# A change to a kernel

A Trainium2 kernel in raw Bass. Each change is traced through the code before it is run; then its result is given, and at the end why.

## The inputs

The reference program's inputs, by name, type and shape:

~~~text
x: float32 [8, 256, 256]
ctx_768: float32 [8, 120, 192]
L0_xattn_W_proj: float32 [192, 256]
L0_xattn_b_proj: float32 [256]
L0_xattn_g_state: float32 [256]
L0_xattn_beta_state: float32 [256]
L0_xattn_g_input: float32 [256]
L0_xattn_beta_input: float32 [256]
L0_xattn_g_out: float32 [256]
L0_xattn_beta_out: float32 [256]
L0_xattn_W_u: float32 [512, 256]
L0_xattn_b_u: float32 [256]
L0_xattn_W_r: float32 [512, 256]
L0_xattn_b_r: float32 [256]
L0_xattn_W_n: float32 [512, 256]
L0_xattn_b_n: float32 [256]
L1_xattn_ln1_g: float32 [256]
L1_xattn_ln1_b: float32 [256]
L1_xattn_a1_Wq: float32 [256, 1024]
L1_xattn_a1_Wk: float32 [256, 1024]
L1_xattn_a1_Wv: float32 [256, 1024]
L1_xattn_a1_Wo: float32 [1024, 256]
L1_xattn_a1_bo: float32 [256]
L1_xattn_ln2_g: float32 [256]
L1_xattn_ln2_b: float32 [256]
L1_xattn_a2_Wq: float32 [256, 1024]
L1_xattn_a2_Wk: float32 [192, 1024]
L1_xattn_a2_Wv: float32 [192, 1024]
L1_xattn_a2_Wo: float32 [1024, 256]
L1_xattn_a2_bo: float32 [256]
L1_xattn_ln3_g: float32 [256]
L1_xattn_ln3_b: float32 [256]
L1_xattn_ff_Wp: float32 [256, 2048]
L1_xattn_ff_bp: float32 [2048]
L1_xattn_ff_Wo: float32 [1024, 256]
L1_xattn_ff_bo: float32 [256]
~~~

## The kernel

This version passes the check below. Parts that the changes do not touch are left out, as marked.

~~~python
from collections import namedtuple
from contextlib import ExitStack
import concourse.bass as bass
from concourse import mybir
F32 = mybir.dt.float32
F32R = mybir.dt.float32r
ALU = mybir.AluOpType
ACT = mybir.ActivationFunctionType
AX = mybir.AxisListType
B, S, D = 8, 256, 256
SC, DC = 120, 192
HEADS, DH = 16, 64
PAIRS = HEADS // 2
FF = 1024
KT = D // 128
NT = S // 128
# ... lines 17 to 22 left out
VW = 2 * DH
# ... lines 24 to 46 left out
A1W, A2W = "L1_xattn_a1_W", "L1_xattn_a2_W"
# ... lines 48 to 60 left out
UNITS = [FIRST] + [whole(0, c, c * CH) for c in range(1, 4)] \
    + [columns(A1W + "q", 0), columns(A1W + "k", 0), columns(A1W + "q", 1), columns(A1W + "k", 1)] \
    + [columns(A1W + "v", 0), columns(A1W + "v", 1), whole(1, 6, 2048), whole(1, 7, 3072)] \
    + [columns(A2W + "v", 0), columns(A2W + "k", 0), columns(A2W + "q", 0), columns(A2W + "k", 1),
       columns(A2W + "q", 1), columns(A2W + "v", 1), whole(2, 6, 2048), whole(2, 7, 3072)] \
    + [whole(3, c, 4096 + c * CH) for c in range(4)] + [whole(3, 4, 0), whole(3, 5, 1024)]
Phase = namedtuple("Phase", "n cols gamma beta bias wo")
A1 = Phase(1, S, "L1_xattn_ln1_g", "L1_xattn_ln1_b", "L1_xattn_a1_bo", "L1_xattn_a1_Wo")
A2 = Phase(2, SC, "L1_xattn_ln2_g", "L1_xattn_ln2_b", "L1_xattn_a2_bo", "L1_xattn_a2_Wo")
FFN = Phase(3, 0, "L1_xattn_ln3_g", "L1_xattn_ln3_b", "L1_xattn_ff_bo", "L1_xattn_ff_Wo")
# ... lines 71 to 84 stand in the diff
    return 4 * B + 2 * (b - B) + c + 1
def values_until(b, g):
    return value_product(b, g // 4 + (2 if b < B else 0))
def build(nc, x, ctx_p, weights, params, rows, ident_in, x1_dram, x2_dram, x3_dram, out):
    es = ExitStack()
    with es:
        def sb(name, shape, dt=F32, where=es):
            return where.enter_context(nc.sbuf_tensor(name, shape, dt))
# ... lines 93 to 128 left out
        with ExitStack() as l0:
# ... lines 130 to 157 left out
            cand = sb("l0_cand", [128, KT, L0T * 128], where=l0)
            rb0 = sb("l0_rows_bc", [128, 3, D], where=l0)
# ... lines 160 to 186 stand in the diff
            xhat = sb("xhat", [128, NT, D], where=l1)
            hf = xhat
            hh = sb("hT_hi", [128, 2, KT, S], F32R, where=l1)
            hl = sb("hT_lo", [128, 2, KT, S], F32R, where=l1)
            mv1 = sb("mean_var_h", [128, NT, 2], where=l1)
            st61 = sb("bn6_h", [128, NT, 6], where=l1)
# ... lines 193 to 198 stand in the diff
            fl = qkl[:, :, 0, :]
        bank = [es.enter_context(nc.psum_tensor(f"bank{i}", [128, 512], F32)) for i in range(8)]
# ... lines 201 to 204 left out
        zeros_ready = sem("zeros_ready")
        zeros_step = sem("zeros_step")
# ... lines 207 to 209 left out
        z = {n: sem("l0_" + n) for n in (
            "x_in0", "x_in1", "c_in0", "c_in1", "rows_in", "xT", "cT", "xT_full", "xT_hi", "xT_split", "cT_hi", "cT_split", "stats",
# ... lines 212 to 228 left out
        def wcols(name, kt, lo_col, n):
            a = AT[name] + kt * NCOL[name] + lo_col
            return WH[:, a:a + n], WL[:, a:a + n]
# ... lines 232 to 242 left out
        def unit_of(buf, n):
            u = UNITS[n]
            part = buf[:, u.at:u.at + u.width].rearrange("p (a n) -> p a n", a=2)
            return part[:, :, u.half * HALF:(u.half + 1) * HALF]
        def weights_hi(act, n):
            act.wait_ge(staged[n % STAGES], staged_until(n))
            src, dst = stage[:, n % STAGES, :].rearrange("p (a n) -> p a n", a=2), unit_of(WH, n)
            if UNITS[n].scaled:
                nc.scalar.mul(dst, src, DH ** -0.5).then_inc(w_hi_ready, 1)
            else:
                nc.scalar.copy(dst, src).then_inc(w_hi_ready, 1)
        def weights_lo(dve, n):
# ... lines 255 to 257 left out
            if UNITS[n].scaled:
                nc.vector.scalar_tensor_tensor(out=dst, in0=src, scalar=DH ** -0.5, in1=hi,
                                               op0=ALU.mult, op1=ALU.subtract).then_inc(w_ready, 1)
            else:
                nc.vector.tensor_tensor(dst, src, hi, ALU.subtract).then_inc(w_ready, 1)
# ... lines 263 to 269 stand in the diff
            return v_bank(b, c)[0:v_rows(b), :].rearrange("p (g e d) -> p g e d", g=4, e=2)
        def v_dst(b, c, low):
            part = vv[0:v_rows(b), c // 2, c % 2 * 4 * 2 * VW:(c % 2 + 1) * 4 * 2 * VW]
            part = part.rearrange("p (g s d) -> p g s d", g=4, s=4)
            return part[:, :, 1:3, :] if low else part[:, :, 0:4:3, :]
# ... lines 275 to 277 left out
            return bank[4][:, :].rearrange("p (k n) -> p k n", k=KT)[:, :, 0:L0B * SC]
# ... lines 279 to 287 stand in the diff
            return bank[3 if c == 1 or b == B else 7]
        def k_src(b, c, e):
            return k_bank(b, c)[e * DH:(e + 1) * DH, 0:4 * SC].rearrange("p (g n) -> p g n", g=4)
        def k_dst(buf, c, e):
            return buf[e * DH:(e + 1) * DH, 4 * c:4 * c + 4, e * SC:(e + 1) * SC]
        def q_bank(b, c):
            return bank[7 if c == 0 and b == B else 3]
        def q_src(b, c):
            return q_bank(b, c)[:, :].rearrange("p (g n) -> p g n", g=2)
# ... lines 297 to 304 left out
        def pT_both(G):
            return bank[4 + G % 2][0:SC, :].rearrange("p (e n) -> p e n", e=2)
# ... lines 307 to 312 left out
        def apart(engine):
            engine.sem_inc(passed, 1)
        block = es.enter_context(nc.Block())
        @block.sync
        def _(sp):
            for a in (z, y):
                sp.sem_inc(a["stored"], 16)
# ... lines 320 to 375 left out
            def spread_sums(G):
# ... lines 377 to 381 left out
                for e in range(2):
                    sp.dma_start(rT[e * DH:(e + 1) * DH, G % DEEP, :],
                                 sums_dram[G % DEEP, e:e + 1, :].partition_broadcast(DH)).then_inc(y[f"rT{G % 2}"], 16)
# ... lines 385 to 393 left out
            for G in range(STEPS):
                b, i = divmod(G, PAIRS)
# ... lines 396 to 402 left out
                if i == 3 and b >= 1:
# ... lines 404 to 410 stand in the diff
                if b == B - 1 and 2 <= i < 6:
# ... lines 412 to 424 left out
        def _(pool):
# ... lines 426 to 481 left out
            def split_o(G):
                pool.wait_ge(y["o_sum"], G + 1)
                pool.wait_ge(*spread_until(G))
                if G >= 1:
                    pool.wait_ge(y["o_lo"], G)
# ... lines 487 to 491 left out
                nc.gpsimd.tensor_tensor(oh[:, G % PAIRS, :], on[:, :], ones[:, :], ALU.mult).then_inc(y["o_hi"], 1)
                pool.wait_ge(y["o_hi"], G + 1)
                nc.gpsimd.tensor_tensor(ol[:, G % PAIRS, :], on[:, :], oh[:, G % PAIRS, :].bitcast(F32),
                                        ALU.subtract).then_inc(y["o_lo"], 1)
            def zero_keys(c, read):
                pool.wait_ge(y["scores"], read)
                pool.wait_ge(y["o_lo"], read - 1)
                for n, k_ in enumerate((kdh, kdl)):
                    nc.gpsimd.memset(k_[0:DH, 4 * c:4 * c + 4, SC:2 * SC].bitcast(F32), 0.0).then_inc(zeros_step, 1)
                    pool.wait_ge(zeros_step, 4 * c + 2 * n + 1)
# ... lines 502 to 507 stand in the diff
                    zero_keys(0, G)
                if b == B and i == 0:
                    zero_keys(1, G)
                if i == 0:
                    inverse_std(b + 1)
                if i == 3:
# ... lines 514 to 519 stand in the diff
            state_scale(0)
            full_xT(0)
# ... lines 522 to 537 left out
        def _(act):
# ... lines 539 to 542 left out
            def hi_xT(it):
# ... lines 544 to 546 left out
                for kt in range(KT):
                    nc.scalar.copy(xTh[:, kt, :], bank[(5, 0)[kt]][:, :]).then_inc(z["xT_hi"], 1)
            def hi_context(it):
                act.wait_ge(z["cT"], it + 1)
                nc.scalar.copy(cTh[:, :, :], first_c()).then_inc(z["cT_hi"], 1)
# ... lines 552 to 557 left out
            def hi_tokens(it):
                act.wait_ge(z["tok_full"], it + 1)
                nc.scalar.copy(tkh[:, :, :], tkf[:, :, :]).then_inc(z["tok_hi"], 1)
# ... lines 561 to 566 left out
            def hi_pT(it):
                act.wait_ge(z["pT"], it + 1)
                nc.scalar.copy(pTh0[:, :], bank[2][0:SC, :]).then_inc(z["pT_hi"], 1)
            def state_gains(it):
# ... lines 571 to 575 left out
                for kt in range(KT):
                    act.wait_ge(z["ps_full"], KT * it + kt + 1)
                    nc.scalar.copy(psh[:, kt, :], psf[:, kt, :]).then_inc(z["ps_hi"], 1)
            def routed_gains(it):
# ... lines 580 to 584 left out
                for kt in range(KT):
                    act.wait_ge(z["in_full"], KT * it + kt + 1)
                    nc.scalar.copy(inh[:, kt, :], inf[:, kt, :]).then_inc(z["in_hi"], 1)
# ... lines 588 to 658 left out
            def prepare(b):
                act.wait_ge(y["h_full"], (b + 1) * KT)
                nc.scalar.copy(hh[:, b % 2, :, :], hf[:, :, :]).then_inc(y["h_hi"], 1)
            def round_context(b):
                act.wait_ge(y["cT"], b - B + 1)
                nc.scalar.copy(c_hi(b)[:, :, :], c_src(b)).then_inc(y["cT_hi"], 1)
            def softmax_pair(G):
                cols = cols_of(G)
                for e in range(2):
                    act.wait_ge(y["negmax"], 2 * G + e + 1)
                    for t in range(NT):
                        last = nc.scalar.activation(p[:, G % 2, e, t * cols:(t + 1) * cols],
# ... lines 671 to 674 left out
            def round_pT(G):
                if cols_of(G) == S:
                    for e in range(2):
                        act.wait_ge(y["pT"], 2 * G + e + 1)
                        nc.scalar.copy(pTh[:, G % 2, e, :], bank[4 + e][:, :]).then_inc(y["pT_hi"], 1)
                else:
                    act.wait_ge(y["pT"], 2 * G + 2)
                    nc.scalar.copy(pTh[0:SC, G % 2, :, 0:S], pT_both(G)).then_inc(y["pT_hi"], 2)
            def copy_low_values(G):
                act.wait_ge(y["o"], G + 1)
                if G >= 2:
                    act.wait_ge(y["o_sum"], G - 1)
                nc.scalar.copy(ob[0:DH, G % 2, :], o_bank(G)[DH:128, 0:S])
                nc.scalar.copy(ob[DH:128, G % 2, :], o_bank(G)[0:DH, S:2 * S]).then_inc(y["o_low"], 1)
            def round_self(b, g):
                act.wait_ge(y["qk"], products_until(b, g))
                nc.scalar.copy(qkh[:, g, :, :], qk_src(b, g)).then_inc(y["qk_hi"], 1)
            def round_keys(b, c):
                act.wait_ge(y["qk"], key_product(b, c))
# ... lines 694 to 699 stand in the diff
            def round_values(b, c):
                act.wait_ge(y["v"], value_product(b, c))
                nc.scalar.copy(v_dst(b, c, False), v_src(b, c)).then_inc(y["v_hi"], 1)
            def step_self(G):
                b, i = divmod(G, PAIRS)
                turn = b == B - 1
                if i == 4:
                    round_values(b, 1)
                if i == 5:
                    round_values(b, 3)
                if i == 6:
                    if turn:
                        round_queries(B, 0)
                    else:
                        round_values(b + 1, 0)
# ... lines 715 to 726 left out
                elif i == 6:
                    round_queries(B, 1)
# ... lines 729 to 736 left out
                if turn and i == 7:
                    round_context(B + 1)
# ... lines 739 to 746 stand in the diff
                round_pT(G)
                if G + 1 < STEPS:
# ... lines 749 to 768 stand in the diff
                for j in range(FF // 128):
# ... lines 770 to 782 left out
            def round_f(it, j):
# ... lines 784 to 786 left out
                nc.scalar.copy(fh[:, j, :], fu[:, j % 2, :]).then_inc(y["f_hi"], 1)
# ... lines 788 to 820 left out
        def _(dve):
# ... lines 822 to 832 left out
            def normalise(dst, src, stat, inv, n, done):
                for t in range(n):
                    nc.vector.tensor_scalar(dst(t), src(t), stat[:, t, 0:1], inv[:, t:t + 1],
                                            ALU.subtract, ALU.mult).then_inc(done, 1)
# ... lines 837 to 862 left out
            def lo_context(it):
                dve.wait_ge(z["cT_hi"], it + 1)
                nc.vector.tensor_tensor(cTl[:, :], first_c()[:, 0, :], cTh[:, 0, :].bitcast(F32), ALU.subtract)
                nc.vector.tensor_tensor(cTh[RC:2 * RC, 1, :], first_c()[RC:2 * RC, 1, :],
                                        cTh[RC:2 * RC, 1, :].bitcast(F32), ALU.subtract).then_inc(z["cT_split"], 1)
# ... lines 868 to 881 left out
            def lo_tokens(it):
                dve.wait_ge(z["tok_hi"], it + 1)
                nc.vector.tensor_tensor(tkl[:, :, :], tkf[:, :, :], tkh[:, :, :].bitcast(F32),
                                        ALU.subtract).then_inc(z["tok_split"], 1)
# ... lines 886 to 891 left out
            def lo_pT(it):
                dve.wait_ge(z["pT_hi"], it + 1)
                nc.vector.tensor_tensor(pTl0[:, :], bank[2][0:SC, :], pTh0[:, :].bitcast(F32),
                                        ALU.subtract).then_inc(z["pT_split"], 1)
# ... lines 896 to 930 left out
            def lo_reset(it):
                for m in range(KT):
                    dve.wait_ge(z["rps_hi"], it * KT + m + 1)
                    nc.vector.scalar_tensor_tensor(out=rpl[:, m, :], in0=tr[:, m, :], scalar=0.5,
                                                   in1=rph[:, m, :].bitcast(F32), op0=ALU.mult,
                                                   op1=ALU.subtract).then_inc(z["rps_split"], 1)
# ... lines 937 to 1007 left out
            def prepare_full(b, bk):
                dve.wait_ge(y["hT"], b + 1)
                for kt in range(KT):
                    nc.vector.tensor_scalar(hf[:, kt, :], bank[bk][:, kt * S:(kt + 1) * S],
                                            pcol(phase_of(b).gamma, kt), pcol(phase_of(b).beta, kt), ALU.mult, ALU.add
                                            ).then_inc(y["h_full"], 1)
            def prepare_lo(b):
                dve.wait_ge(y["h_hi"], b + 1)
                nc.vector.tensor_tensor(hl[:, b % 2, :, :], hf[:, :, :], hh[:, b % 2, :, :].bitcast(F32),
                                        ALU.subtract).then_inc(y["h_split"], 1)
            def context_low(b):
                dve.wait_ge(y["cT_hi"], b - B + 1)
                nc.vector.tensor_tensor(c_lo(b)[:, :], c_src(b)[:, 0, :], c_hi(b)[:, 0, :].bitcast(F32), ALU.subtract)
                nc.vector.tensor_tensor(c_hi(b)[RC:2 * RC, 1, :], c_src(b)[RC:2 * RC, 1, :],
                                        c_hi(b)[RC:2 * RC, 1, :].bitcast(F32), ALU.subtract).then_inc(y["cT_lo"], 1)
# ... lines 1023 to 1042 left out
            def pT_low(G):
                if cols_of(G) == S:
                    for e in range(2):
                        dve.wait_ge(y["pT_hi"], 2 * G + e + 1)
                        nc.vector.tensor_tensor(pTl[:, G % 2, e, :], bank[4 + e][:, :],
                                                pTh[:, G % 2, e, :].bitcast(F32),
                                                ALU.subtract).then_inc(y["pT_lo"], 1)
                else:
                    dve.wait_ge(y["pT_hi"], 2 * G + 2)
                    nc.vector.tensor_tensor(pTl[0:SC, G % 2, :, 0:S], pT_both(G),
                                            pTh[0:SC, G % 2, :, 0:S].bitcast(F32),
                                            ALU.subtract).then_inc(y["pT_lo"], 2)
            def add_low_values(G):
                dve.wait_ge(y["o_low"], G + 1)
                if G >= DEEP:
                    dve.wait_ge(y["o_norm"], G - DEEP + 1)
                nc.vector.tensor_tensor(of[0:DH, G % DEEP, :], o_bank(G)[0:DH, 0:S], ob[0:DH, G % 2, :],
                                        ALU.add)
                nc.vector.tensor_tensor(of[DH:128, G % DEEP, :], o_bank(G)[DH:128, S:2 * S], ob[DH:128, G % 2, :],
# ... lines 1062 to 1075 left out
            def self_low(b, g):
                dve.wait_ge(y["qk_hi"], products_until(b, g))
                nc.vector.tensor_tensor(qkl[:, g, :, :], qk_src(b, g), qkh[:, g, :, :].bitcast(F32),
                                        ALU.subtract).then_inc(y["qk_lo"], 1)
            def keys_low(b, c):
                dve.wait_ge(y["qk_hi"], key_product(b, c))
                for e in range(2):
# ... lines 1083 to 1088 stand in the diff
                                        qkh[:, 2 * c:2 * c + 2, 0, :].bitcast(F32),
                                        ALU.subtract).then_inc(y["qk_lo"], 1)
            def values_low(b, c):
                dve.wait_ge(y["v_hi"], value_product(b, c))
                nc.vector.tensor_tensor(v_dst(b, c, True), v_src(b, c), v_dst(b, c, False).bitcast(F32),
                                        ALU.subtract).then_inc(y["v_lo"], 1)
            def step_self(G):
                b, i = divmod(G, PAIRS)
# ... lines 1097 to 1139 left out
            def step_cross(G):
                b, i = divmod(G, PAIRS)
                more = b + 1 < 2 * B
                inverse_sums(G)
                if G + 1 < STEPS:
                    row_max(G + 1)
                if i == 2:
# ... lines 1147 to 1154 stand in the diff
                pT_low(G)
                if i == 0:
                    prepare_stats(b + 1)
                if i == 1:
# ... lines 1159 to 1177 stand in the diff
                nc.vector.tensor_tensor(fl[:, j, :], fu[:, j % 2, :], fh[:, j, :].bitcast(F32),
                                        ALU.subtract).then_inc(y["f_lo"], 1)
# ... lines 1180 to 1242 left out
        def _(pe):
# ... lines 1244 to 1254 left out
            def context_product(dst, w, x, weights_stay):
                (wh0, wl0), (wh1, wl1), (xh0, xl0, x1) = *w, x
                pairs = ((wh0, xh0), (wh0, xl0), (wl0, xh0), (wh1, x1), (wl1, x1))
                for i, (a, c) in enumerate(pairs):
                    last = nc.tensor.matmul(dst, *((a, c) if weights_stay else (c, a)), start=(i == 0), stop=(i == 4))
                return last
# ... lines 1261 to 1293 left out
            def first_scores(it):
# ... lines 1295 to 1298 left out
                for t in range(L0T):
                    tt, cc = slice(t * 128, (t + 1) * 128), slice(t // NT * SC, (t // NT + 1) * SC)
# ... lines 1301 to 1309 left out
            def first_routed(it):
# ... lines 1311 to 1316 left out
                for t in range(L0T):
                    tt = slice(t * 128, (t + 1) * 128)
# ... lines 1319 to 1412 left out
            def last_group():
# ... lines 1414 to 1421 left out
                pe.wait_ge(y["h_full"], KT)
# ... lines 1423 to 1433 left out
                last.then_inc(y["hT"], 1)
# ... lines 1435 to 1441 stand in the diff
                last.then_inc(y["cT"], 1)
            def scores(G):
                b, g = divmod(G, PAIRS)
# ... lines 1445 to 1450 left out
                    pe.wait_ge(y["exp"], max(STEPS, 2 * G - 2))
# ... lines 1452 to 1457 stand in the diff
                        for n, (lhs, rhs) in enumerate(((qkh, qkh), (qkh, qkl), (qkl, qkh))):
                            for e in range(2):
                                pr = slice(e * DH, (e + 1) * DH)
                                last = nc.tensor.matmul(score_bank(G, e)[:, t * S:(t + 1) * S],
                                                        lhs[pr, g, 0, tt], rhs[pr, g, 1, :],
# ... lines 1463 to 1469 stand in the diff
                    for e in range(2):
                        pe.wait_ge(y["exp"], 2 * G + e + 1)
                        if G == 0 and e == 0:
                            pe.wait_ge(y["v_lo"], value_product(0, 0))
                        if G == 0 and e == 1:
                            pe.wait_ge(y["qk_lo"], products_until(0, 2))
                        if G >= 1:
                            pe.wait_ge(y["pT_lo"], 2 * G + e - 1)
# ... lines 1478 to 1483 left out
                else:
                    pe.wait_ge(y["pT_lo"], 2 * G - 1 if G == STEPS // 2 else 2 * G - 2)
                    for e in range(2):
                        pe.wait_ge(y["exp"], 2 * G + e + 1)
                        for t in range(NT):
                            last = nc.tensor.transpose(pT_both(G)[:, e, t * 128:(t + 1) * 128],
                                                       p[:, G % 2, e, t * SC:(t + 1) * SC], ident[:, :])
                    last.then_inc(y["pT"], 2)
            def weighted_values(G):
                b, g = divmod(G, PAIRS)
                cols = cols_of(G)
                r, tiles = min(cols, 128), NT if cols == S else 1
                if G == 0:
                    pe.wait_ge(z["ohat"], NI)
                if G >= 1:
                    pe.wait_ge(y["o_sum"], G if G < STEPS // 2 else G - 1)
                pe.wait_ge(y["pT_lo"], 2 * G + 2)
                pe.wait_ge(y["v_lo"], values_until(b, g))
                for e in range(2):
                    dst = o_bank(G)[:, e * S:(e + 1) * S]
                    for j in range(tiles):
                        vs = vv[0:r, j, (2 * g + e) * VW:(2 * g + e + 1) * VW]
                        pc = slice(j * S, (j + 1) * S)
                        nc.tensor.matmul(dst, vs, pTh[0:r, G % 2, e, pc], start=(j == 0), stop=False)
                        last = nc.tensor.matmul(dst, vs, pTl[0:r, G % 2, e, pc], start=False, stop=(j == tiles - 1))
                last.then_inc(y["o"], 1)
            def project_out(b, first, last_g):
                if first == 0:
                    if b == 2 * B - 1:
                        pe.wait_ge(y["h_full"], KT * (b + 2))
                    else:
                        pe.wait_ge(y["v_lo"], values_until(b + 1, 0))
                    if b % B == 0:
                        pe.wait_ge(w_ready, 12 if b == 0 else 20)
                for g in range(first, last_g):
                    pe.wait_ge(y["o_lo"], b * PAIRS + g + 1)
                    for t in range(NT):
                        tt = slice(t * 128, (t + 1) * 128)
                        wh, wl = wcols(phase_of(b).wo, g, 0, D)
# ... lines 1523 to 1531 left out
            def project_self(b, g):
# ... lines 1533 to 1537 left out
                elif b == 0 and g == 3:
                    pe.wait_ge(y["v_lo"], value_product(0, 2))
                else:
                    pe.wait_ge(y["qk_lo"], PAIRS * b + g)
# ... lines 1542 to 1545 left out
                last.then_inc(y["qk"], 1)
            def project_values(b, c):
                if b == 0 and c == 0:
                    pe.wait_ge(y["cT_lo"], 1)
                elif b == 0 and c == 2:
                    pe.wait_ge(z["ohat"], LAST)
                else:
                    pe.wait_ge(y["v_lo"], value_product(b, c) - 1)
                if b < B:
                    pe.wait_ge(y["h_full"], KT * ((b + 2) if c in (1, 3) else (b + 1)))
                    pe.wait_ge(y["h_split"], b + 1)
                    if b == 0 and c < 2:
                        pe.wait_ge(w_ready, 9 + c)
                    tt = slice(c // 2 * 128, (c // 2 + 1) * 128)
# ... lines 1560 to 1567 stand in the diff
                dst = v_bank(b, c)[0:v_rows(b), :]
                if b < B:
                    last = product(dst, list(zip(left, w)))
                else:
                    last = context_product(dst, w, (c_hi(b)[:, 0, :], c_lo(b)[:, :], c_hi(b)[:, 1, :]), False)
                last.then_inc(y["v"], 1)
            def project_keys(b, c):
                pe.wait_ge(y["cT_lo"], b - B + (2 if c == 1 and b + 1 < 2 * B else 1))
                if c == 1 or b == B:
                    pe.wait_ge(y["qk_lo"], key_product(b, c) - 1)
                if b == B:
                    pe.wait_ge(w_ready, (14, 16)[c])
                for g in range(4):
                    last = context_product(k_bank(b, c)[:, g * SC:(g + 1) * SC],
# ... lines 1582 to 1591 stand in the diff
                    pe.wait_ge(w_ready, (15, 0, 17)[c])
                h = hidden(b)
                for g in range(2):
                    last = product(q_bank(b, c)[:, g * S:(g + 1) * S],
                                   [(wcols(A2W + "q", kt, (2 * c + g) * 128, 128), h[kt]) for kt in range(KT)])
                last.then_inc(y["qk"], 1)
            def step_self(G):
                b, i = divmod(G, PAIRS)
# ... lines 1600 to 1624 left out
                if i == 5:
                    if turn:
                        project_queries(B, 0)
                    else:
                        project_values(b + 1, 0)
                if i == 6:
                    project_values(b + 1, 0 if turn else 2)
# ... lines 1632 to 1635 left out
            def step_cross(G):
                b, i = divmod(G, PAIRS)
                more = b + 1 < 2 * B
                if G + 1 < STEPS:
# ... lines 1640 to 1653 stand in the diff
                    project_out(b - 1, 6, 8)
# ... lines 1655 to 1664 stand in the diff
                if i == 6:
# ... lines 1666 to 1696 left out
            def down(it, j):
                pe.wait_ge(y["f_lo"], it * 8 + j + 1)
                for t in range(NT):
                    tt = slice(t * 128, (t + 1) * 128)
# ... lines 1701 to 1738 left out
def kernel(**inputs):
# ... lines 1740 to 1745 left out
    def tiles(w):
        k, n = w.shape
        kt = -(-k // 128)
# ... lines 1749 to 1752 left out
    for ws, n in zip(WSETS, WCHUNKS):
        packed = _np.zeros((128, n * CH), f32)
        at = 0
# ... lines 1756 to 1776 left out
~~~

## The check

Each version is built for the chip and then run in the instruction-level simulator with its race detector on. The run must end, and the outputs must be finite and agree with the reference within bounds. A version can fail by a data race, a semaphore race, a deadlock, NaN or inf, wrong values, a read of memory that it has not written, or a refusal by the build. The simulator fills memory that was never written with NaN and refuses most reads of bytes that still belong to an earlier tile.

## Change 1, to the kernel above

~~~diff
--- before.py
+++ after.py
@@ -71,14 +71,25 @@
 STEPS = 2 * B * PAIRS
 def phase_of(b):
     return (A1, A2, FFN)[b // B]
+def cross_order():
+    order = [("k", B, 0), ("q", B, 0), ("q", B, 1), ("k", B, 1), ("q", B, 2), ("q", B, 3)]
+    order += [("k", B + 1, 0), ("q", B + 1, 0), ("q", B + 1, 1), ("k", B + 1, 1), ("q", B + 1, 2), ("q", B + 1, 3)]
+    for b in range(B + 2, 2 * B, 2):
+        order += [(w, b, c) for c in range(4) for w in "kq"] + [("q", b + 1, c) for c in range(4)]
+    return {what: PAIRS * B + n + 1 for n, what in enumerate(order)}
+CROSS = cross_order()
+def two_batches(b):
+    return b >= B + 2
+def key_product(b, c):
+    return CROSS["k", b, c]
+def query_product(b, c):
+    return CROSS["q", b, c]
 def products_until(b, g):
     if b < B:
         return PAIRS * b + g + 1
-    return PAIRS * B + 6 * (b - B) + (2, 2, 3, 3, 5, 5, 6, 6)[g]
-def key_product(b, c):
-    return PAIRS * B + 6 * (b - B) + (1, 4)[c]
-def query_product(b, c):
-    return PAIRS * B + 6 * (b - B) + (2, 3, 5, 6)[c]
+    if two_batches(b):
+        return max(key_product(b - b % 2, g // 2), query_product(b, g // 2))
+    return max(key_product(b, g // 4), query_product(b, g // 2))
 def value_product(b, c):
     if b < B:
         return 4 * b + (1, 3, 2, 4)[c]
@@ -160,27 +171,27 @@
             x1o = sb("l0_out", [128, L0T, D], where=l0)
         with ExitStack() as l1:
             cin = sb("ctx_in", [SC, D], where=l1)
-            ch = sb("cT_hi", [128, KT, SC], F32R, where=l1)
-            cl = sb("cT_lo", [128, SC], F32R, where=l1)
+            ch = sb("cT_hi", [128, KT, 2, SC], F32R, where=l1)
+            cl = sb("cT_lo", [128, 2, SC], F32R, where=l1)
             xb = sb("x_plus_bias", [128, 2, NT, D], where=l1)
             negmax = sb("negmax", [128, 2, NT, 2], where=l1)
             expsum = sb("expsum", [128, 2, NT, 2], where=l1)
             rs = sb("rsum", [128, 2, NT * 2], where=l1)
             ones = sb("ones", [128, S], where=l1)
-            qkh = sb("qkT_hi", [128, PAIRS, 2, S], F32R, where=l1)
-            qkl = sb("qkT_lo", [128, PAIRS, 2, S], F32R, where=l1)
-            vv = sb("v_hi_lo", [128, NT, HEADS * VW], F32R, where=l1)
-            p = sb("p", [128, 2, 2, NT * S], where=l1)
-            pTh = sb("pT_hi", [128, 2, 2, NT * S], F32R, where=l1)
-            pTl = sb("pT_lo", [128, 2, 2, NT * S], F32R, where=l1)
+            with ExitStack() as named:
+                qkh = sb("qkT_hi", [128, PAIRS, 2, S], F32R, where=named)
+                qkl = sb("qkT_lo", [128, PAIRS, 2, S], F32R, where=named)
+                vv = sb("v_hi_lo", [128, NT, HEADS * VW], F32R, where=named)
+                p = sb("p", [128, 2, 2, NT * S], where=named)
+                pTh = sb("pT_hi", [128, 2, 2, NT * S], F32R, where=named)
+                pTl = sb("pT_lo", [128, 2, 2, NT * S], F32R, where=named)
+            keys = sb("keys", [128, 9 * PAIRS * S], F32R, where=l1)
             rT = sb("rsumT", [128, DEEP, S], where=l1)
             of = sb("oT", [128, DEEP, S], where=l1)
             ob = sb("oT_low_values", [128, 2, S], where=l1)
             on = sb("oT_scaled", [128, S], where=l1)
             oh = sb("oT_hi", [128, PAIRS, S], F32R, where=l1)
             ol = sb("oT_lo", [128, PAIRS, S], F32R, where=l1)
-            ch2 = sb("cT_hi2", [128, KT, SC], F32R, where=l1)
-            cl2 = sb("cT_lo2", [128, SC], F32R, where=l1)
             sb("below_x_in", [128, 152], where=l1)
             xo = sb("x_out", [128, NT, D], where=l1)
             xin = sb("x_in", [128, NT, D], where=l1)
@@ -193,6 +204,9 @@
             rstd1 = sb("rstd_h", [128, NT], where=l1)
             kdh = qkh[:, :, 1, 0:2 * SC]
             kdl = qkl[:, :, 1, 0:2 * SC]
+            kh_at, kl_at = (S, 7 * PAIRS * S + S), (2 * PAIRS * S + S, 5 * PAIRS * S + S)
+            kdh2, kdl2 = (keys[:, a - S:a - S + 2 * PAIRS * S].rearrange("p (g s n) -> p g s n", g=PAIRS, s=2)[:, :, 1, 0:2 * SC]
+                          for a in (kh_at[1], kl_at[1]))
             gl = p[:, 0, 0, :].rearrange("p (a n) -> p a n", a=2)
             fu = p[:, 0, 1, :].rearrange("p (a n) -> p a n", a=2)
             fh = qkh[:, :, 0, :]
@@ -263,7 +277,7 @@
         def v_bank(b, c):
             if b == 0 and c in (0, 2):
                 return bank[(4, 0, 3)[c]]
-            return bank[7 if b < B or c == 0 else 3]
+            return bank[7 if b < B or c == 0 or (two_batches(b) and b % 2 == 0) else 3]
         def v_rows(b):
             return 128 if b < B else SC
         def v_src(b, c):
@@ -279,9 +293,22 @@
         def c_bank(b):
             return bank[4 if b == B else 3]
         def c_hi(b):
-            return (ch, ch2)[b % 2]
+            return ch[:, :, b % 2, :]
         def c_lo(b):
-            return (cl, cl2)[b % 2]
+            return cl[:, b % 2, :]
+        def c_both():
+            return (ch[:, 0, :, :].rearrange("p a n -> p (a n)"), cl[:, :, :].rearrange("p a n -> p (a n)"),
+                    ch[:, 1, :, :].rearrange("p a n -> p (a n)"))
+        def keys_of(b):
+            return (kdh2, kdl2) if two_batches(b) and b % 2 else (kdh, kdl)
+        def kk_bank(j):
+            return bank[7 if j == 0 else 3]
+        def kk_src(j, e):
+            return kk_bank(j)[e * DH:(e + 1) * DH, 0:4 * SC].rearrange("p (g a n) -> p g a n", g=2, a=2)
+        def kk_dst(at, j, e):
+            first = at[0] + 2 * j * 2 * S + e * SC
+            one = keys[e * DH:(e + 1) * DH, first:first + 1]
+            return bass.AP(one.tensor, one.offset, [one.ap[0], [2 * S, 2], [at[1] - at[0], 2], [1, SC]])
         def c_src(b):
             return c_bank(b)[:, :].rearrange("p (k n) -> p k n", k=KT)[:, :, 0:SC]
         def k_bank(b, c):
@@ -404,7 +431,7 @@
                     store(b - 1)
                 if i == 4:
                     load(b + 2)
-                if i == 5 and B < b + 2 < 2 * B:
+                if i == (0 if b % 2 and b > B else 5) and B < b + 2 < 2 * B:
                     load_context(b + 2)
                 if b == 1 and i < 4:
                     load_weights(sp, 12 + i, 13 + i)
@@ -502,6 +529,13 @@
                     nc.gpsimd.memset(k_[DH:128, 4 * c:4 * c + 4, 0:SC].bitcast(F32), 0.0).then_inc(zeros_step, 1)
                     pool.wait_ge(zeros_step, 4 * c + 2 * n + 2)
                 pool.sem_inc(zeros_ready, 1)
+            def zero_second_keys(c):
+                for n, k_ in enumerate((kdh2, kdl2)):
+                    nc.gpsimd.memset(k_[0:DH, 4 * c:4 * c + 4, SC:2 * SC].bitcast(F32), 0.0).then_inc(zeros_step, 1)
+                    pool.wait_ge(zeros_step, 8 + 4 * c + 2 * n + 1)
+                    nc.gpsimd.memset(k_[DH:128, 4 * c:4 * c + 4, 0:SC].bitcast(F32), 0.0).then_inc(zeros_step, 1)
+                    pool.wait_ge(zeros_step, 8 + 4 * c + 2 * n + 2)
+                pool.sem_inc(zeros_ready, 1)
             def step(G):
                 b, i = divmod(G, PAIRS)
                 if b == B - 1 and i == 4:
@@ -514,6 +548,8 @@
                     add_bias(b + 1)
                 if G >= 1:
                     split_o(G - 1)
+                if b == B and i in (4, 5):
+                    zero_second_keys(i - 4)
             def first_constants():
                 nc.gpsimd.memset(ones[:, :], 1.0).then_inc(neg_half_ready, 1)
                 pool.wait_ge(neg_half_ready, 2)
@@ -694,6 +730,11 @@
                 for e in range(2):
                     last = nc.scalar.copy(k_dst(kdh, c, e), k_src(b, c, e))
                 last.then_inc(y["qk_hi"], 1)
+            def round_two_keys(b, j):
+                act.wait_ge(y["qk"], key_product(b, j))
+                for e in range(2):
+                    last = nc.scalar.copy(kk_dst(kh_at, j, e), kk_src(j, e))
+                last.then_inc(y["qk_hi"], 1)
             def round_queries(b, c):
                 act.wait_ge(y["qk"], query_product(b, c))
                 nc.scalar.copy(qkh[:, 2 * c:2 * c + 2, 0, :], q_src(b, c)).then_inc(y["qk_hi"], 1)
@@ -739,8 +780,10 @@
             def step_cross(G):
                 b, i = divmod(G, PAIRS)
                 more = b + 1 < 2 * B
-                if i == 5 and more:
+                if i == 5 and b == B:
                     round_keys(b + 1, 0)
+                if i == 5 and more and b % 2 == 1:
+                    round_two_keys(b + 1, 0)
                 if i == 6 and more:
                     round_values(b + 1, 0)
                 copy_low_values(G - 1)
@@ -749,20 +792,41 @@
                     softmax_pair(G + 1)
                 if i == 3:
                     prepare(b + 1)
-                if i == 0:
-                    round_keys(b, 1)
-                if i in (1, 2):
-                    round_queries(b, i + 1)
-                if i == 3:
-                    round_values(b, 1)
-                if i in (5, 6) and more:
-                    round_queries(b + 1, i - 5)
+                if not two_batches(b):
+                    if i == 0:
+                        round_keys(b, 1)
+                    if i == 1 and b == B + 1:
+                        round_values(b, 1)
+                    if i in (1, 2):
+                        round_queries(b, i + 1)
+                    if i == 3 and b == B:
+                        round_values(b, 1)
+                elif b % 2 == 0:
+                    if i in (0, 2):
+                        round_two_keys(b, 2 + i // 2)
+                    if i in (1, 3):
+                        round_queries(b, 2 + i // 2)
+                    if i == 4:
+                        round_values(b, 1)
+                else:
+                    if i == 0:
+                        round_values(b, 1)
+                    if i in (1, 2):
+                        round_queries(b, i + 1)
+                if i == 5 and more:
+                    round_queries(b + 1, 0)
+                if b % 2 == 0 and i == 6:
+                    round_queries(b + 1, 1)
+                if b % 2 == 1 and more and i == 6:
+                    round_two_keys(b + 1, 1)
+                if b % 2 == 1 and more and i == 7:
+                    round_queries(b + 1, 1)
                 if b == B and i in (3, 4):
                     act.wait_ge(y["wo"], B)
                     weights_hi(act, 15 + i)
                 if not more and i >= 3:
                     weights_hi(act, 17 + i)
-                if i == 7 and b + 2 < 2 * B:
+                if i == (3 if b % 2 else 7) and b + 2 < 2 * B:
                     round_context(b + 2)
             def feed_forward(b):
                 it = b - 2 * B
@@ -1083,6 +1147,12 @@
                     last = nc.vector.tensor_tensor(k_dst(kdl, c, e), k_src(b, c, e), k_dst(kdh, c, e).bitcast(F32),
                                                    ALU.subtract)
                 last.then_inc(y["qk_lo"], 1)
+            def two_keys_low(b, j):
+                dve.wait_ge(y["qk_hi"], key_product(b, j))
+                for e in range(2):
+                    last = nc.vector.tensor_tensor(kk_dst(kl_at, j, e), kk_src(j, e), kk_dst(kh_at, j, e).bitcast(F32),
+                                                   ALU.subtract)
+                last.then_inc(y["qk_lo"], 1)
             def queries_low(b, c):
                 dve.wait_ge(y["qk_hi"], query_product(b, c))
                 nc.vector.tensor_tensor(qkl[:, 2 * c:2 * c + 2, 0, :], q_src(b, c),
@@ -1147,8 +1217,10 @@
                     residual(b - 1)
                 if i == 3:
                     prepare_full(b + 1, 7)
-                if i == 5 and more:
+                if i == 5 and b == B:
                     keys_low(b + 1, 0)
+                if i == 5 and more and b % 2 == 1:
+                    two_keys_low(b + 1, 0)
                 if i == 6 and more:
                     values_low(b + 1, 0)
                 add_low_values(G - 1)
@@ -1159,19 +1231,40 @@
                     prepare_xhat(b + 1)
                 if i == 4:
                     prepare_lo(b + 1)
-                if i == 0:
-                    keys_low(b, 1)
-                if i in (1, 2):
-                    queries_low(b, i + 1)
-                if i == 3:
-                    values_low(b, 1)
-                if i in (5, 6) and more:
-                    queries_low(b + 1, i - 5)
+                if not two_batches(b):
+                    if i == 0:
+                        keys_low(b, 1)
+                    if i == 1 and b == B + 1:
+                        values_low(b, 1)
+                    if i in (1, 2):
+                        queries_low(b, i + 1)
+                    if i == 3 and b == B:
+                        values_low(b, 1)
+                elif b % 2 == 0:
+                    if i in (0, 2):
+                        two_keys_low(b, 2 + i // 2)
+                    if i in (1, 3):
+                        queries_low(b, 2 + i // 2)
+                    if i == 4:
+                        values_low(b, 1)
+                else:
+                    if i == 0:
+                        values_low(b, 1)
+                    if i in (1, 2):
+                        queries_low(b, i + 1)
+                if i == 5 and more:
+                    queries_low(b + 1, 0)
+                if b % 2 == 0 and i == 6:
+                    queries_low(b + 1, 1)
+                if b % 2 == 1 and more and i == 6:
+                    two_keys_low(b + 1, 1)
+                if b % 2 == 1 and more and i == 7:
+                    queries_low(b + 1, 1)
                 if b == B and i in (3, 4):
                     weights_lo(dve, 15 + i)
                 if not more and i >= 3:
                     weights_lo(dve, 17 + i)
-                if i == 7 and b + 2 < 2 * B:
+                if i == (3 if b % 2 else 7) and b + 2 < 2 * B:
                     context_low(b + 2)
             def f_low(it, j):
                 dve.wait_ge(y["f_hi"], it * 8 + j + 1)
@@ -1435,7 +1528,7 @@
             def context(b):
                 pe.wait_ge(y["c_in"], 32 * (b - B + 1))
                 if b > B:
-                    pe.wait_ge(y["qk_lo"], query_product(b - 1, 1))
+                    pe.wait_ge(y["qk_lo"], query_product(b - 2, 3) if two_batches(b) and b % 2 else query_product(b - 1, 1))
                 for kt in range(KT):
                     last = nc.tensor.transpose(c_bank(b)[:, kt * 256:kt * 256 + SC], cin[:, kt * 128:(kt + 1) * 128],
                                                ident[0:SC, 0:SC])
@@ -1452,6 +1545,9 @@
                 pe.wait_ge(y["qk_lo"], products_until(b, g))
                 if b == B and g in (0, 4):
                     pe.wait_ge(zeros_ready, 1 + g // 4)
+                if b == B + 3 and g in (0, 4):
+                    pe.wait_ge(zeros_ready, 3 + g // 4)
+                kh, kl = keys_of(b)
                 for t in range(NT):
                     tt = slice(t * 128, (t + 1) * 128)
                     if b < B:
@@ -1463,7 +1559,7 @@
                                                         start=(n == 0), stop=(n == 2))
                     else:
                         last = product(score_bank(G, 0)[:, t * S:t * S + 2 * SC],
-                                       [((qkh[:, g, 0, tt], qkl[:, g, 0, tt]), (kdh[:, g, :], kdl[:, g, :]))])
+                                       [((qkh[:, g, 0, tt], qkl[:, g, 0, tt]), (kh[:, g, :], kl[:, g, :]))])
                 last.then_inc(y["scores"], 1)
             def transpose_p(G):
                 if cols_of(G) == S:
@@ -1560,8 +1656,23 @@
                     left = [(hh[:, b % 2, kt, tt], hl[:, b % 2, kt, tt]) for kt in range(KT)]
                 else:
                     pe.wait_ge(y["cT_lo"], b - B + 1)
-                    pe.wait_ge(y["qk_lo"], (query_product(b, 0) if b == B else key_product(b, 0)) if c == 0
-                               else query_product(b, 3))
+                    if c == 0:
+                        if b == B:
+                            pe.wait_ge(y["qk_lo"], query_product(b, 0))
+                        elif b == B + 1 or b % 2 == 0:
+                            pe.wait_ge(y["qk_lo"], key_product(b, 0))
+                        else:
+                            pe.wait_ge(y["v_lo"], value_product(b - 1, 1))
+                    elif b == B:
+                        pe.wait_ge(y["qk_lo"], query_product(b, 3))
+                    elif b == B + 1:
+                        pe.wait_ge(y["qk_lo"], key_product(b, 1))
+                    elif b % 2 == 0:
+                        pe.wait_ge(y["h_full"], KT * (b + 2))
+                    elif b + 1 < 2 * B:
+                        pe.wait_ge(y["cT_lo"], b + 1 - B + 1)
+                    else:
+                        pe.wait_ge(y["qk_lo"], query_product(b, 1))
                     if b == B:
                         pe.wait_ge(w_ready, (13, 18)[c])
                 w = [wcols((A1W if b < B else A2W) + "v", kt, c % 2 * 512, 512) for kt in range(KT)]
@@ -1582,10 +1693,29 @@
                                            [wcols(A2W + "k", kt, (4 * c + g) * 128, 128) for kt in range(KT)],
                                            (c_hi(b)[:, 0, :], c_lo(b)[:, :], c_hi(b)[:, 1, :]), True)
                 last.then_inc(y["qk"], 1)
+            def project_two_keys(b, j):
+                if j == 0:
+                    pe.wait_ge(y["cT_lo"], b + 1 - B + 1)
+                    pe.wait_ge(y["h_full"], KT * (b + 1))
+                else:
+                    pe.wait_ge(y["qk_lo"], query_product(b, j - 1))
+                for g in range(2):
+                    last = context_product(kk_bank(j)[:, g * 2 * SC:(g + 1) * 2 * SC],
+                                           [wcols(A2W + "k", kt, (2 * j + g) * 128, 128) for kt in range(KT)],
+                                           c_both(), True)
+                last.then_inc(y["qk"], 1)
             def project_queries(b, c):
                 pe.wait_ge(y["h_split"], b + 1)
-                if c == 0:
+                if c == 0 and two_batches(b) and b % 2 == 0:
+                    pe.wait_ge(y["cT_lo"], b + 1 - B + 1)
+                elif c == 0 and two_batches(b):
+                    pe.wait_ge(y["qk_lo"], query_product(b - 1, 3))
+                elif c == 0:
                     pe.wait_ge(y["v_lo"], values_until(b - 1, 7))
+                elif two_batches(b) and b % 2 == 0:
+                    pe.wait_ge(y["qk_lo"], key_product(b, c))
+                elif c == 2 and b > B:
+                    pe.wait_ge(y["v_lo"], value_product(b, 1))
                 else:
                     pe.wait_ge(y["qk_lo"], query_product(b, c) - 1)
                 if b == B and c in (0, 2):
@@ -1640,14 +1770,35 @@
                     scores(G + 1)
                 weighted_values(G - 1)
                 transpose_p(G)
-                if i == 0:
-                    project_keys(b, 1)
-                if i in (1, 2):
-                    project_queries(b, i + 1)
-                if i == 3:
-                    project_values(b, 1)
-                if i in (5, 6) and more:
-                    project_queries(b + 1, i - 5)
+                if not two_batches(b):
+                    if i == 0:
+                        project_keys(b, 1)
+                    if i == 1 and b == B + 1:
+                        project_values(b, 1)
+                    if i in (1, 2):
+                        project_queries(b, i + 1)
+                    if i == 3 and b == B:
+                        project_values(b, 1)
+                elif b % 2 == 0:
+                    if i in (0, 2):
+                        project_two_keys(b, 2 + i // 2)
+                    if i in (1, 3):
+                        project_queries(b, 2 + i // 2)
+                    if i == 4:
+                        project_values(b, 1)
+                else:
+                    if i == 0:
+                        project_values(b, 1)
+                    if i in (1, 2):
+                        project_queries(b, i + 1)
+                if i == 5 and more:
+                    project_queries(b + 1, 0)
+                if b % 2 == 0 and i == 6:
+                    project_queries(b + 1, 1)
+                if b % 2 == 1 and more and i == 6:
+                    project_two_keys(b + 1, 1)
+                if b % 2 == 1 and more and i == 7:
+                    project_queries(b + 1, 1)
                 if i == 0:
                     project_out(b - 1, 3 if b == B else 5, 6)
                 if i == 1:
@@ -1655,10 +1806,12 @@
                 if i == 2:
                     pe.wait_ge(y["out"], b)
                     prepare(b + 1, 7)
-                if i == 4 and more:
+                if i == 4 and b == B:
                     pe.wait_ge(y["h_full"], KT * (b + 2))
                     project_keys(b + 1, 0)
-                if i == 7 and b + 2 < 2 * B:
+                if i == 4 and more and b % 2 == 1:
+                    project_two_keys(b + 1, 0)
+                if i == (3 if b % 2 else 7) and b + 2 < 2 * B:
                     context(b + 2)
                 if i == 5 and more:
                     project_values(b + 1, 0)
~~~

### Trace

1. The diff in order.
- `CROSS` numbers the cross products, and `key_product`, `query_product` and `products_until` read it.
- `ch`/`cl` hold two batches and `ch2`/`cl2` go. `keys` is laid over qkh, qkl, vv, p, pTh and pTl.
- `kh_at`, `kl_at`, `kdh2`, `kdl2`, `kk_bank`, `kk_src`, `kk_dst` and `c_both` are new. `v_bank` gives bank 7 to c=1 of even b≥10.
- SP: odd b>8 loads its context at i=0. Pool: `zero_second_keys` at b=8, i=4 and 5.
- ACT, DVE and PE: paired key products, moved queries, values and contexts, and new waits on qk_lo, v_lo, cT_lo and h_full.

2. Numbering. B=8, so k8,0=65, q8,0=66, q8,1=67, k8,1=68, q8,2=69, q8,3=70. Batch 9 takes 71 to 76. For batch 10, k and q alternate over 77 to 84, and q11,0..3 take 85 to 88. PE issues k(10,0) at (9,4), q(10,0) at (9,5), k(10,1) at (9,6), q(10,1) at (9,7), then k2, q2, k3, q3 at (10,0..3), q(11,0) and q(11,1) at (10,5) and (10,6), q(11,2) and q(11,3) at (11,1) and (11,2), and k(12,0)=89 at (11,4). ACT and DVE take the same sequence: k(10,0) at the head of (9,5) precedes q(10,0) at its tail. The last group ends at q(15,3)=112. Values run (8,1), (9,0), (9,1), (10,0), (10,1), (11,0), (11,1), as `value_product` counts. The numbers match.

3. Does `keys` cover the right bytes? A unit is PAIRS*S=2048 elements: qkh 0-2, qkl 2-4, vv 4-6 (2*16*128=4096), p 6-7, pTh 7-8, pTl 8-9. The total is 9, the width of `keys`. `kdh2` starts at unit 7 and takes columns 256..495 of each 512 block in pTh and pTl. `kdl2` starts at unit 5: vv tile 1, then p. Cross steps use pTh and pTl columns 0:S, p columns 0:240 and vv tile 0. No cross data lies there.

4. Is the hand-built AP legal? `kk_dst` keeps `one.ap[0]` as its partition dimension; later steps are 512, then 14336 (kh) or 6144 (kl), then 1. The Trainium skill (SBUF) says that partitions come from dim 0 alone and that a step must fit 16 bits. Both hold, and each access stays inside the `keys` row. For j=3, e=1 the last kh element is 14592+3072+120+512+119=18415, below 18432. `kk_src` splits 480 columns as (g, a, n), which is how `c_both` with [a, n] moving columns fills the bank. Even b is a=0 and odd b is a=1, matching `b % 2`.

5. Can the second group of a paired product erase the first? Each `start` clears bits of the bank, not data (Trainium skill, PSUM). Group g=0 has finished before g=1 starts, so its values stay.

6. Are the zeros safe? At G=68 `split_o(67)` waits for o_sum 68, behind the PE value products of G=67. PE completed those of G=63 before, so tile 1 of vv, the self halves of p, pTh and pTl are consumed. zeros_step was 8 after `zero_keys`; the new waits run 9 to 16. zeros_ready reaches 3 and 4, which `scores` awaits at b=11, g=0 and 4. The zeroed corners and the `kk_dst` blocks are disjoint and together fill all 240 columns.

7. Do new keys overwrite live ones? k(12,0) replaces g=0,1 of batch 11 after PE issue at (11,4); their scores ran at (10,7) and (11,0). k(12,1) at (11,6) follows scores g=2,3 at (11,1) and (11,2). k(12,2) at (12,0) follows all of batch 11. MATMULs finish in program order, and ACT waits for qk, so the reads precede the writes.
Queries likewise: q(10,1) at (9,7) replaces g=2,3 of batch 9, long read.

8. Bank 3. context(10) at (8,7) waits q(9,1)=73. keys(9,1) waits cT_lo 3. v(9,1) waits qk_lo 74, and q(9,2) waits v_lo(9,1). q(9,3) waits 75. context(11) at (9,3) waits 76. q(10,0) waits cT_lo 4, k(10,1) waits 78, q(10,1) waits 79, and so on to q(10,3)=84. q(11,0) waits 84, q(11,1) waits 85, context(12) waits 86, v(11,1) waits cT_lo 5, q(11,2) waits v_lo(11,1), context(13) waits 88. At b=15 v(15,1) waits q(15,1)=110. Each predecessor's last reader is DVE, so the chain is closed.

9. Bank 7. prepare(10,7) at (9,2) is read by `prepare_full(10)`, giving h_full 22; k(10,0) waits for 22. v(10,0) waits qk_lo 77. At (10,4) v(10,1) waits h_full 24, from prepare(11); v(11,0) waits v_lo(10,1). The opening `project_out` waits for `values_until(b + 1, 0)`, consistent with it following v(b+1,0). The new uses at i=4 sit after `prepare` and before it.

10. Do the moved contexts destroy operands? context(11) refills ch a=1 after (9,3); keys(9,1) and v(9,1) were issued at (9,0) and (9,1). context(13) at (11,3) follows v(11,1) at (11,0). context(12) at (10,7) follows k(10,3) at (10,2) and v(10,1) at (10,4). Writes to a=0 and a=1 are separate columns.

11. Value buffer: v(11,1) at (11,0) replaces g=4..7 of batch 10. `weighted_values(G - 1)`, g=7, is issued before it in that step, and ACT waits for v. v(10,1) at (10,4) is needed at (10,5); DVE makes it in step 4.

12. Deadlock? scores(10,0) at (9,7) needs 78, made at step (9,5). scores g=2 at (10,1) needs 80, from (9,7). g=4 at (10,3) needs 82, from (10,1). g=6 at (10,5) needs 84, from (10,3). k(10,0) at (9,4) needs cT_lo 4, from DVE's (9,3). SP loads context 11 at (9,0), after context(10) at (8,7); the wait inside `load_context` is left out, but the order of contexts permits it. No cycle appears.

13. Space and overlay with l0: ch and cl grow by 360 elements, exactly what ch2 and cl2 held, so x_in and everything above stay put. Buffers from xb through ol move up 1440 bytes. Their overlap with late l0 buffers depends on lines left out, so the printed code shows neither a race nor safety there.

14. FFN: gl and fu cover p, including `kdl2`. Their writes come after FFN products, which PE issues after scores(127); program order covers the last key read.

15. Weighing: no fault follows from the printed lines. The riskiest new access is the refill of `kdh2`/`kdl2` by k(12,0) while batch 11 still scores, closed by `act.wait_ge(y["qk"], key_product(b, j))` behind earlier PE scores. The 1440-byte shift against l0 remains the unseen risk, as a data race. A pass is forecast.

Verdict before the run: it passes the check (chance of passing: 77 in 100).

### Result

The version read memory that it had not written, or went out of bounds.

~~~text
RuntimeError: Attempt to read data for sbuf tensor qkT_hi (id: 73) accessed memory that's potentially conflicting with
  - keys (line 103, 
~~~

## Trying a fix

The refused read is through `qkT_hi` (id 73), on bytes conflicting with `keys`. Line 103, printed after `keys`, is the `return` of `sb` after the change's 11 added lines; the rest is cut. Leaving `named` frees six allocations, and `keys` is laid over their 9 * 2048 = 18432 elements. From batch 8 on, `zero_second_keys` and then `kk_dst` write as `keys`, while `scores` reads even batches through `kdh`, a view of `qkT_hi`. The read that was refused is not shown, but that split ownership likely stopped it. The `keys = sb(...)` line set it off. A repair needs one allocation with every name a view. Changing `kdh` alone would leave `kdl`, the values, `p`, `pTh` and `pTl` under two owners.

~~~diff
--- before.py
+++ after.py
@@ -179,12 +179,11 @@
             rs = sb("rsum", [128, 2, NT * 2], where=l1)
             ones = sb("ones", [128, S], where=l1)
-            with ExitStack() as named:
-                qkh = sb("qkT_hi", [128, PAIRS, 2, S], F32R, where=named)
-                qkl = sb("qkT_lo", [128, PAIRS, 2, S], F32R, where=named)
-                vv = sb("v_hi_lo", [128, NT, HEADS * VW], F32R, where=named)
-                p = sb("p", [128, 2, 2, NT * S], where=named)
-                pTh = sb("pT_hi", [128, 2, 2, NT * S], F32R, where=named)
-                pTl = sb("pT_lo", [128, 2, 2, NT * S], F32R, where=named)
             keys = sb("keys", [128, 9 * PAIRS * S], F32R, where=l1)
+            qkh, qkl = (keys[:, at * PAIRS * S:(at + 2) * PAIRS * S].rearrange("p (g s n) -> p g s n", g=PAIRS, s=2)
+                        for at in (0, 2))
+            vv = keys[:, 4 * PAIRS * S:6 * PAIRS * S].rearrange("p (t n) -> p t n", t=NT)
+            p, pTh, pTl = (keys[:, at * PAIRS * S:(at + 1) * PAIRS * S].rearrange("p (a e n) -> p a e n", a=2, e=2)
+                           for at in (6, 7, 8))
+            p = p.bitcast(F32)
             rT = sb("rsumT", [128, DEEP, S], where=l1)
             of = sb("oT", [128, DEEP, S], where=l1)
~~~

All key, value and probability accesses now belong to `keys`, so a read under one name no longer meets bytes owned by another. Offsets and the total of 18432 elements stay the same. New risks are a left-out line that needs a tensor rather than a view, and a build refusal because `p` is written as F32 inside an F32R allocation. The shift of 1440 bytes over the first layer may still hide a race. A pass is more likely than not. Chance of passing: 70 in 100.

The patched version was refused by the build.

~~~text
DOES NOT COMPILE: [INTERNAL_ERROR] [NCC_INLA001] Unhandled exception with message: === BIR verification failed ===
Reason: Instruction output is consumed by FP32r matmult I-9567 but is not rounded to FP32r
Instruction: I-2919
Opcode: Activation
Instruction Source: (Activation: I-2919)Source Kernel "kernel:"File "kernel.py",line 705
Output index: 0
Argument AP:
Access Pattern: [[18432,128],[1,256]]
Offset: 12288
Memory Location: {keys}@SB<0,112096>(128x73728)#Internal DebugInfo: <keys||[128, 18432]>
[cut]
~~~

### A second try, on top of the first

The first patch fell short; its cause stays untested, because the build refused the version before the simulator ran. The named Activation writes at offset 12288 = 6 * 2048 in `keys`, 256 elements: `p`, written as F32 through `p.bitcast(F32)`. An FP32r matmult, I-9567, counts as its consumer, since that patch put `p` into the allocation that holds the matmul operands. Rounding `p` would cost precision. A repair must keep `p` apart, yet read each key through its own allocation. `kdl2` can live in tile 1 of `vv`, 8 * 256 elements free in the cross steps, and `kdh2` in one allocation for `pTh` and `pTl`. The copies then go batch by batch; the paired matmuls stay. The message is cut after its Memory Location line.

~~~diff
--- before.py
+++ after.py
@@ -179,11 +179,11 @@
             rs = sb("rsum", [128, 2, NT * 2], where=l1)
             ones = sb("ones", [128, S], where=l1)
-            keys = sb("keys", [128, 9 * PAIRS * S], F32R, where=l1)
-            qkh, qkl = (keys[:, at * PAIRS * S:(at + 2) * PAIRS * S].rearrange("p (g s n) -> p g s n", g=PAIRS, s=2)
-                        for at in (0, 2))
-            vv = keys[:, 4 * PAIRS * S:6 * PAIRS * S].rearrange("p (t n) -> p t n", t=NT)
-            p, pTh, pTl = (keys[:, at * PAIRS * S:(at + 1) * PAIRS * S].rearrange("p (a e n) -> p a e n", a=2, e=2)
-                           for at in (6, 7, 8))
-            p = p.bitcast(F32)
+            qkh = sb("qkT_hi", [128, PAIRS, 2, S], F32R, where=l1)
+            qkl = sb("qkT_lo", [128, PAIRS, 2, S], F32R, where=l1)
+            vv = sb("v_hi_lo", [128, NT, HEADS * VW], F32R, where=l1)
+            p = sb("p", [128, 2, 2, NT * S], where=l1)
+            pT = sb("pT_hi_lo", [128, 2 * PAIRS * S], F32R, where=l1)
+            pTh, pTl = (pT[:, at * PAIRS * S:(at + 1) * PAIRS * S].rearrange("p (a e n) -> p a e n", a=2, e=2)
+                        for at in range(2))
             rT = sb("rsumT", [128, DEEP, S], where=l1)
             of = sb("oT", [128, DEEP, S], where=l1)
@@ -204,7 +204,7 @@
             kdh = qkh[:, :, 1, 0:2 * SC]
             kdl = qkl[:, :, 1, 0:2 * SC]
-            kh_at, kl_at = (S, 7 * PAIRS * S + S), (2 * PAIRS * S + S, 5 * PAIRS * S + S)
-            kdh2, kdl2 = (keys[:, a - S:a - S + 2 * PAIRS * S].rearrange("p (g s n) -> p g s n", g=PAIRS, s=2)[:, :, 1, 0:2 * SC]
-                          for a in (kh_at[1], kl_at[1]))
+            kdh2 = pT[:, :].rearrange("p (g s n) -> p g s n", g=PAIRS, s=2)[:, :, 1, 0:2 * SC]
+            kdl2 = vv[:, 1, :].rearrange("p (g n) -> p g n", g=PAIRS)[:, :, 0:2 * SC]
+            kh_at, kl_at = (kdh, kdh2), (kdl, kdl2)
             gl = p[:, 0, 0, :].rearrange("p (a n) -> p a n", a=2)
             fu = p[:, 0, 1, :].rearrange("p (a n) -> p a n", a=2)
@@ -303,10 +303,9 @@
         def kk_bank(j):
             return bank[7 if j == 0 else 3]
-        def kk_src(j, e):
-            return kk_bank(j)[e * DH:(e + 1) * DH, 0:4 * SC].rearrange("p (g a n) -> p g a n", g=2, a=2)
-        def kk_dst(at, j, e):
-            first = at[0] + 2 * j * 2 * S + e * SC
-            one = keys[e * DH:(e + 1) * DH, first:first + 1]
-            return bass.AP(one.tensor, one.offset, [one.ap[0], [2 * S, 2], [at[1] - at[0], 2], [1, SC]])
+        def kk_src(j, e, a):
+            both = kk_bank(j)[e * DH:(e + 1) * DH, 0:4 * SC].rearrange("p (g a n) -> p g a n", g=2, a=2)
+            return both[:, :, a, :]
+        def kk_dst(at, j, e, a):
+            return at[a][e * DH:(e + 1) * DH, 2 * j:2 * j + 2, e * SC:(e + 1) * SC]
         def c_src(b):
             return c_bank(b)[:, :].rearrange("p (k n) -> p k n", k=KT)[:, :, 0:SC]
@@ -733,5 +732,6 @@
                 act.wait_ge(y["qk"], key_product(b, j))
                 for e in range(2):
-                    last = nc.scalar.copy(kk_dst(kh_at, j, e), kk_src(j, e))
+                    for a in range(2):
+                        last = nc.scalar.copy(kk_dst(kh_at, j, e, a), kk_src(j, e, a))
                 last.then_inc(y["qk_hi"], 1)
             def round_queries(b, c):
@@ -1150,6 +1150,7 @@
                 dve.wait_ge(y["qk_hi"], key_product(b, j))
                 for e in range(2):
-                    last = nc.vector.tensor_tensor(kk_dst(kl_at, j, e), kk_src(j, e), kk_dst(kh_at, j, e).bitcast(F32),
-                                                   ALU.subtract)
+                    for a in range(2):
+                        last = nc.vector.tensor_tensor(kk_dst(kl_at, j, e, a), kk_src(j, e, a),
+                                                       kk_dst(kh_at, j, e, a).bitcast(F32), ALU.subtract)
                 last.then_inc(y["qk_lo"], 1)
             def queries_low(b, c):
~~~

No two of these allocations now share bytes, and `p` is again its own F32 tensor, so both messages should go. The order and the total of 18432 elements stay as in the failing version. Semaphore counts stay, since only the last of the four copies increments. Left as risks are the 1440-byte shift over the first layer, which the earlier run may not have reached judging, and a left-out use of `vv` tile 1. A pass is likelier than a failure. Chance of passing: 74 in 100.

The patched version passed the check.

The run confirms that separate allocations satisfy the check, and that no second fault remained which it can see; the patched version was not run on a chip. It does not prove each hunk alone. The first try's sentence "A repair needs one allocation with every name a view" is false: the patch that passed keeps five allocations that share no bytes. The patch cures the fault for the check and keeps the paired products. It gives up the paired key copies: ACT and DVE each issue four instructions per product instead of two. The forecast on the 1440-byte shift was a guess at left-out lines.

## Why change 1 failed

The stated check refuses most reads of bytes that still belong to an earlier tile; the simulator applied such an ownership rule to these tensors. Before the change `k_dst(kdh, c, e)` wrote the keys and `scores` read `kdh`, so one owner served both. The build's message gives a second rule, here for an Activation: its output, when an FP32r matmult counts as its consumer, must be rounded to FP32r. A chip sees only addresses.

On a chip. Only the checker objects to this; by the code and the pages no harm to the result on a chip follows (not run).

The trace in hindsight. Step 3 left out the deciding question, although its offsets hold. It asked "Does `keys` cover the right bytes?", answered with a width of 9 units, and took matching addresses as enough. It never asked under which name the bytes are written and then read, although step 1 had already noted that `keys` is laid over the six buffers.

The printed code showed it. `kk_dst` starts from `one = keys[...]`, while `kdh = qkh[:, :, 1, 0:2 * SC]` stays on `qkT_hi`, and `keys_of` returns it for every even cross batch. Step 4 checked the same access pattern for strides, bounds and the order of the batches, and not for its tensor name.

Step 15's claim that "no fault follows from the printed lines" is false. It called the refill of the second key buffers the riskiest access and closed it with `act.wait_ge(y["qk"], key_product(b, j))`. That wait orders accesses and does not change ownership. It named the 1440-byte shift as the other risk; the patched version keeps that shift and passes.

Step 14's claim that `gl` and `fu` "cover p, including `kdl2`" is also false: both views are of `p[:, 0]`, half of `p`, and `kdl2` begins in tile 1 of `vv`, as step 3 says. The product numbers of step 2 and the bound of 18415 in step 4 hold.

To carry over. When a change frees tensors and allocates another over them while both names stay in use, follow each byte by tensor name from its write to its read: matching offsets and semaphore order do not satisfy a check on ownership.
